# Two-layer cross-attention with bias key/value rows and a GELU MLP

A Trainium2 kernel in raw Bass, and a series of changes to it. Each change is traced through the code, then its result is given.

The kernel runs two cross-attention layers and a GELU MLP, each behind a layer norm, with all engines programmed as separate instruction streams. Pool splits weights, context and queries into high and low parts, and the tensor engine sums three partial products per term in PSUM. In each layer it goes through 56 row tiles: it forms logits in banks 0 to 2, the vector engine takes the row maximum, the scalar engine exponentiates, and transposed pieces pass through `TP` to the weighted context. The heads are then projected in pairs through `C_BANK` and summed in `Y_BANK`, and the MLP uses the same path with GELU. Counting semaphores, those in `started_by` each raised once by `INIT` on the producer's queue, order every hand-over between engines, and several buffers share SBUF addresses or PSUM banks over time.

## The inputs

The reference program's inputs, by name, type and shape:

~~~text
x: float32 [8, 56, 256]
ctx_2048: float32 [8, 1500, 256]
L0_xattn_ln1_scale: float32 [256]
L0_xattn_ln1_offset: float32 [256]
L0_xattn_wq1: float32 [256, 2048]
L0_xattn_bq1: float32 [2048]
L0_xattn_wk1: float32 [256, 2048]
L0_xattn_bk1: float32 [2048]
L0_xattn_wv1: float32 [256, 2048]
L0_xattn_bv1: float32 [2048]
L0_xattn_wo1: float32 [2048, 256]
L0_xattn_bo1: float32 [256]
L0_xattn_bias_k1: float32 [1, 1, 16, 128]
L0_xattn_bias_v1: float32 [1, 1, 16, 128]
L0_xattn_ln2_scale: float32 [256]
L0_xattn_ln2_offset: float32 [256]
L0_xattn_wq2: float32 [256, 2048]
L0_xattn_bq2: float32 [2048]
L0_xattn_wk2: float32 [256, 2048]
L0_xattn_bk2: float32 [2048]
L0_xattn_wv2: float32 [256, 2048]
L0_xattn_bv2: float32 [2048]
L0_xattn_wo2: float32 [2048, 256]
L0_xattn_bo2: float32 [256]
L0_xattn_bias_k2: float32 [1, 1, 16, 128]
L0_xattn_bias_v2: float32 [1, 1, 16, 128]
L0_xattn_ln_mlp_scale: float32 [256]
L0_xattn_ln_mlp_offset: float32 [256]
L0_xattn_w_fc1: float32 [256, 1024]
L0_xattn_b_fc1: float32 [1024]
L0_xattn_w_fc2: float32 [1024, 256]
L0_xattn_b_fc2: float32 [256]
~~~

## The kernel

This version passes the check below. Parts that the changes do not touch are left out, as marked.

~~~python
import concourse.bass as bass
from concourse import mybir
from contextlib import ExitStack
F32 = mybir.dt.float32
F32R = mybir.dt.float32r
ALU = mybir.AluOpType
ACT = mybir.ActivationFunctionType
X = mybir.AxisListType.X
ds = bass.ds
LAYERS, B, Q, D, H, K, T, F = 2, 8, 56, 256, 16, 128, 1500, 1024
P = 128
DC = D // P
ROWS = B * Q
RG = 4
RGP = ROWS // RG
FLAT = H * Q
TILES = FLAT // P
NT = B * TILES
CT = 125
NCT = T // CT
GRP = 4
NG = NCT // GRP
PIECES = 4
PCT = NCT // PIECES
PT_COLS = T // PIECES
BANK = 512
SPANS = [(0, BANK), (BANK, 2 * BANK), (2 * BANK, T)]
FT = F // P
QUADS = H // 4
JOBS_Q, JOBS_L = H, 2 * H
SCALE = float(K) ** -0.5
LN_EPS = 1e-5
HI, LO = 0, 1
TERMS = ((HI, HI), (HI, LO), (LO, HI))
COL_LN = 0
COL_BQ = COL_LN + 3 * 2 * DC
COL_BV = COL_BQ + LAYERS * H
COL_B1 = COL_BV + LAYERS * H
N_COLS = COL_B1 + FT
INIT = 1
LN_CHAIN = 8
EXTRA = 80
def build(nc, x_rows, ctx_nat, ctx_tr, weights, cols, out_bias, key_rows, head_rows, value_rows,
          ident_in, mask_in, lb_scratch, pb_scratch, out):
    stack = ExitStack()
    with stack:
        place_at = [(nc.sbuf_base + 63) // 64 * 64]
        def sb(name, shape, dtype):
            size = 4
            for n in shape[1:]:
                size *= n
            at = place_at[0]
            place_at[0] += (size + 31) // 32 * 32
            return nc.alloc_sbuf_tensor_at(name, shape, dtype, offset=at)
        def sem(name):
            return stack.enter_context(nc.semaphore(name))
# ... lines 57 to 98 left out
        N_TR, N_NAT = DC * 2 * T, NCT * 2 * D
# ... lines 100 to 115 left out
        place_at[0] = after_ln
        cs = [sb(f"cs{s}", [P, 2, ROWS], F32R) for s in range(2)]
        y_lo = [sb(f"y_lo{s}", [RGP, D], F32) for s in range(2)]
        pm = [sb(f"pm{s}", [EXTRA, ROWS], F32R) for s in range(2)]
        p80 = sb("p80", [EXTRA, ROWS], F32R)
        dv80 = sb("dv80", [EXTRA, K], F32R)
        pb_tiles = sb("pb_tiles", [NT, P], F32)
        oth_at = place_at[0]
        oth = [sb(f"oth{s}", [P, 2, DC, ROWS], F32R) for s in range(2)]
        assert place_at[0] <= end
        place_at[0] = oth_at
        g32 = [sb(f"g32_{s}", [P, ROWS], F32) for s in range(2)]
        assert place_at[0] <= end
        place_at[0] = qt_at
        hrow = sb("hrow", [H, 3, LAYERS, K], F32)
        vrow = sb("vrow", [EXTRA, 2, LAYERS, K], F32)
        hprod = sb("hprod", [H, LAYERS, K], F32)
        logits = stack.enter_context(nc.psum_tensor("logits", [P, 3 * BANK], F32))
        single = [stack.enter_context(nc.psum_tensor(f"bank{i}", [P, BANK], F32)) for i in range(3, 8)]
        bank = [logits[:, i * BANK:(i + 1) * BANK] for i in range(3)] + [t[:, :] for t in single]
        TP = [bank[3], bank[4], bank[7]]
        O_BANK, OT_BANK = bank[5], bank[6]
        LN_BANK = [bank[6], bank[7]]
        Q_BANK = [bank[3], bank[4]]
        QP_BANK = [[bank[5], bank[6]], [bank[0], bank[1]]]
        C_BANK = [bank[3], bank[4]]
        Y_BANK = [bank[0], bank[1], bank[2], bank[5]]
# ... lines 143 to 171 left out
        tp_mm, pt_hi, pt_lo = sem("tp_mm"), sem("pt_hi"), sem("pt_lo")
        pv_mm, onlo_ready, on_ready = sem("pv_mm"), sem("onlo_ready"), sem("on_ready")
        ot_mm, ot_out = sem("ot_mm"), sem("ot_out")
        pb_tr, pb_ready, pb_written, pb_in = sem("pb_tr"), sem("pb_ready"), sem("pb_written"), sem("pb_in")
        x80_step = sem("x80_step")
        pm_ready = [sem(f"pm_ready{s}") for s in range(2)]
        oth_hi = [sem(f"oth_hi{s}") for s in range(2)]
        oth_lo = [sem(f"oth_lo{s}") for s in range(2)]
        c_mm = [sem(f"c_mm{s}") for s in range(2)]
        c_hi = [sem(f"c_hi{s}") for s in range(2)]
        c_lo = [sem(f"c_lo{s}") for s in range(2)]
        g32_ready = [sem(f"g32_ready{s}") for s in range(2)]
        xb_ready, ylo_ready, xs_ready, x_ready = sem("xb_ready"), sem("ylo_ready"), sem("xs_ready"), sem("x_ready")
        out_written = sem("out_written")
        settled = sem("settled")
        N_CONSTS = 9
        def settle(eng):
            eng.sem_inc(settled, 1)
        started_by = {
            "pe": [*w_used, xt_mm, *q_mm, *qp_mm, lb_mm, lb_tr, s_mm, tp_mm, pv_mm, ot_mm, pb_tr, *c_mm],
            "act": [ln_sqrt, h_hi, *q_hi, *qp_out0, exp_done, pe_done, pt_hi, onlo_ready, ot_out, *oth_hi,
                    *c_hi, *g32_ready, ylo_ready],
            "dve": [x_ready, ln_stats, ln_aggr, ln_chain, xn_ready, h32_ready, h_lo, cq_ready, *gp_used, *q_lo,
                    *qp_out1, lb_rows_ready, lb_ready, mx_step, max_ready, den_ready, rden_ready, pn_ready,
                    pt_lo, on_ready, pb_ready, *oth_lo, *c_lo, xb_ready, xs_ready],
            "pool": [zeroed, setup_step, ctx_hi, ctx_lo, *w_hi, *w_lo, dk_step, *gp_ready, qs_hi, qs_lo,
                     x80_step, *pm_ready],
        }
        def start(eng, name):
            for counter in started_by[name]:
                eng.sem_inc(counter, INIT)
        qt_flat = qt[:].rearrange("p c b f -> p c (b f)")
        def head_rows_of(h):
            return qt[:, :, :, ds(h * Q, Q)]
        def ctx_tr_part(slot, half, part, lo, hi):
            at = (half * 2 + part) * T
            return ctx[:, ds(slot, 1), at + lo:at + hi].rearrange("p a t -> p (a t)")
        def ctx_nat_tile(slot, t, width):
            at = N_TR + t * 2 * D
            return ctx[0:CT, ds(slot, 1), at:at + width].rearrange("p a t -> p (a t)")
        def as_f32(ap):
            return ap.bitcast(F32)
        def batch_qrows(ap):
            return ap.rearrange("p (b q) -> p b q", b=B)
        block = stack.enter_context(nc.Block())
        @block.sync
        def _(sp):
            def load_weight(job, s, n):
                sp.wait_ge(w_lo[s], INIT + n)
                sp.dma_start(w_raw[s][:], weights[ds(job, 1)].rearrange("a p n -> (a p) n")).then_inc(w_in[s], 16)
            def load_piece(batch, n, p):
                sp.wait_ge(ctx_lo, INIT + 2 * n)
                sp.dma_start(nat_stage[:], ctx_nat[ds(batch, 1), ds(p, 1)].rearrange(
                    "a b t c d -> (a b t) c d")).then_inc(nat_in, 16)
                sp.dma_start(tr_stage[:], ctx_tr[ds(batch, 1), ds(p, 1)].rearrange(
                    "a b p c t -> (a b p) c t")).then_inc(tr_in, 16)
# ... lines 228 to 274 left out
        def _(pool):
            def split_weight(s, n):
                pool.wait_ge(w_in[s], (n + 1) * 16)
                pool.wait_ge(w_used[s], INIT + n)
                settle(pool)
                nc.gpsimd.tensor_copy(w[s][:, HI, :], w_raw[s][:]).then_inc(w_hi[s], 1)
                pool.wait_ge(w_hi[s], INIT + n + 1)
                settle(pool)
                nc.gpsimd.tensor_tensor(w[s][:, LO, :], w_raw[s][:], as_f32(w[s][:, HI, :]),
                                        ALU.subtract).then_inc(w_lo[s], 1)
            def split_piece(slot, n, p):
                at = p * (PCT * 2 * D)
# ... lines 287 to 291 left out
                settle(pool)
                nc.gpsimd.tensor_copy(nat[:, :, HI, :], nat_stage[:]).then_inc(ctx_hi, 1)
                pool.wait_ge(tr_in, n * 16 + 16)
                settle(pool)
                nc.gpsimd.tensor_copy(tr[:, :, HI, :], tr_stage[:]).then_inc(ctx_hi, 1)
                pool.wait_ge(ctx_hi, INIT + n * 2 + 2)
                settle(pool)
                nc.gpsimd.tensor_tensor(nat[:, :, LO, :], nat_stage[:], as_f32(nat[:, :, HI, :]),
                                        ALU.subtract).then_inc(ctx_lo, 1)
                nc.gpsimd.tensor_tensor(tr[:, :, LO, :], tr_stage[:], as_f32(tr[:, :, HI, :]),
                                        ALU.subtract).then_inc(ctx_lo, 1)
            def split_q(tile, n):
                src = qt_flat[:, :, ds(tile * P, P)]
                nc.gpsimd.tensor_copy(qs[:, HI], src).then_inc(qs_hi, 1)
                pool.wait_ge(qs_hi, INIT + n + 1)
                settle(pool)
                nc.gpsimd.tensor_tensor(qs[:, LO], src, as_f32(qs[:, HI]), ALU.subtract).then_inc(qs_lo, 1)
            start(pool, "pool")
            nc.gpsimd.memset(vrow[:], 0.0).then_inc(zeroed, 1)
            nc.gpsimd.memset(p80_raw[:], 0.0).then_inc(zeroed, 1)
            pool.wait_ge(consts_in, 16 * N_CONSTS)
            nc.gpsimd.tensor_tensor(dv[:], vrow[:, 0], vrow[:, 1], ALU.subtract).then_inc(setup_step, 1)
            nc.gpsimd.tensor_tensor(hprod[:], hrow[:, 0], hrow[:, 1], ALU.subtract).then_inc(setup_step, 1)
            pool.wait_ge(setup_step, INIT + 2)
            settle(pool)
            nc.gpsimd.tensor_tensor(hprod[:], hprod[:], hrow[:, 2], ALU.mult).then_inc(setup_step, 1)
            with pool.Fori(0, LAYERS) as l:
                pool.wait_ge(krow_in, l * 16 + 16)
                settle(pool)
                nc.gpsimd.tensor_tensor(key_row[:, 0], key_row[:, 0], key_row[:, 1],
                                        ALU.subtract).then_inc(dk_step, 1)
                pool.wait_ge(dk_step, INIT + l * 2 + 1)
                pool.wait_ge(x_ready, INIT + l * RG)
                settle(pool)
                nc.gpsimd.partition_broadcast(dk_all[:], key_row[:, 0], channels=P).then_inc(dk_step, 1)
                pool.wait_ge(dk_step, INIT + l * 2 + 2)
                settle(pool)
                with pool.Fori(0, QUADS) as quad:
                    for u in range(4):
                        s, n = u % 2, quad * 2 + u // 2
                        split_weight(s, l * 16 + n)
                        pool.wait_ge(gp_used[s], INIT + l * 8 + n)
                        settle(pool)
                        nc.gpsimd.tensor_tensor(
# ... lines 336 to 349 left out
                def next_q(tile):
                    pool.wait_ge(s_mm, INIT + (l * NT + tile + 2) * 3)
                    settle(pool)
                    split_q(tile + 2, l * NT + tile + 2)
                next_q(0)
                with pool.Fori(0, B - 1) as b:
                    pool.wait_ge(pv_mm, INIT + l * NT + b * TILES)
                    settle(pool)
                    for r in range(1, TILES + 1):
# ... lines 359 to 362 left out
                    next_q(tile)
                for s in range(2):
                    split_weight(s, l * 16 + 8)
                pool.wait_ge(pv_mm, INIT + (l + 1) * NT)
                settle(pool)
                dv_l = dv[:, ds(l, 1), :].rearrange("p a k -> p (a k)")
                nc.gpsimd.tensor_copy(dv80[:], dv_l).then_inc(x80_step, 1)
                pool.wait_ge(x80_step, INIT + l * 4 + 1)
                settle(pool)
                nc.gpsimd.tensor_tensor(dv80[32:64], dv_l[32:64], as_f32(dv80[32:64]),
                                        ALU.subtract).then_inc(x80_step, 1)
                pool.wait_ge(pb_in, l * 48 + 48)
                settle(pool)
                pool.wait_ge(x80_step, INIT + l * 4 + 2)
                settle(pool)
                raw = p80_raw[:].rearrange("p b q -> p (b q)")
                nc.gpsimd.tensor_copy(p80[:], raw).then_inc(x80_step, 1)
                pool.wait_ge(x80_step, INIT + l * 4 + 3)
                settle(pool)
                nc.gpsimd.tensor_tensor(p80[64:EXTRA], raw[64:EXTRA], as_f32(p80[64:EXTRA]),
                                        ALU.subtract).then_inc(x80_step, 1)
                pool.wait_ge(x80_step, INIT + l * 4 + 4)
                settle(pool)
                def mask_extra(h, s, n):
                    pool.wait_ge(c_mm[s], INIT + n)
                    settle(pool)
                    nc.gpsimd.tensor_tensor(pm[s][:], as_f32(p80[:]), mask[:, ds(h, 1)].to_broadcast([EXTRA, ROWS]),
                                            ALU.mult).then_inc(pm_ready[s], 1)
                for s in range(2):
                    mask_extra(s, s, l * 8)
# ... lines 393 to 404 left out
        def _(pe):
            mm = nc.tensor.matmul
            def norm_transposes(m):
                pe.wait_ge(xn_ready, INIT + m * RG + RG)
                for c in range(DC):
                    for g in range(RG):
                        last = nc.tensor.transpose(LN_BANK[c][:, g * RGP:(g + 1) * RGP],
                                                   xn[:, g, c * P:(c + 1) * P], ident[0:RGP, 0:RGP])
                    last.then_inc(xt_mm, 1)
            def project(out_bank, s, moving, more):
                for c in range(DC):
                    for a, m in TERMS:
                        last = mm(out_bank, w[s][:, a, c * P:(c + 1) * P], moving(m, c),
                                  start=(c == 0 and (a, m) == (HI, HI)),
                                  stop=(not more and c == DC - 1 and (a, m) == (LO, HI)))
                return last
            def queries(s, n, job):
                pe.wait_ge(w_lo[s], INIT + job + 1)
                pe.wait_ge(q_lo[s], INIT + n)
                project(Q_BANK[s][:, 0:ROWS], s, lambda m, c: ht[:, m, c, :], False).then_inc(q_mm[s], 1)
            def carried_queries(s, n):
                pe.wait_ge(q_lo[s], INIT + n + 1)
                pe.wait_ge(qp_out0[s], INIT + n)
                pe.wait_ge(qp_out1[s], INIT + n)
                for c in range(DC):
                    for a, m in TERMS:
                        last = mm(QP_BANK[s][c][:, 0:ROWS], w[s][:, a, D + c * P:D + (c + 1) * P], qh[s][:, m, :],
                                  start=(a, m) == (HI, HI), stop=(a, m) == (LO, HI))
                    last.then_inc(qp_mm[s] if c == 0 else w_used[s], 1)
            def exp_transposes(g, n):
                for j in range(GRP):
                    t = g * GRP + j
                    last = nc.tensor.transpose(TP[g][0:CT, j * P:(j + 1) * P], e[:, t * CT:(t + 1) * CT], ident[:])
                last.then_inc(tp_mm, 1)
            def logit_bank(k, slot):
                lo, hi = SPANS[k]
                terms = [(c, a, m) for c in range(DC) for a, m in TERMS]
                for c, a, m in terms:
                    last = mm(logits[:, lo:hi], qs[:, a, c, :], ctx_tr_part(slot, c, m, lo, hi),
                              start=(c, a, m) == terms[0], stop=(c, a, m) == terms[-1])
                last.then_inc(s_mm, 1)
# ... lines 446 to 456 left out
            def context_transposes(n):
                pe.wait_ge(on_ready, INIT + n + 1)
                pe.wait_ge(ot_out, INIT + n)
                for c in range(DC):
                    last = nc.tensor.transpose(OT_BANK[:, c * P:(c + 1) * P], on[:, c * P:(c + 1) * P], ident[:])
                last.then_inc(ot_mm, 1)
            def head_context(s, n, job, extra):
                pe.wait_ge(w_lo[s], INIT + job + 1)
                pe.wait_ge(c_lo[s], INIT + n)
                if extra:
                    pe.wait_ge(oth_lo[s], INIT + n + 1)
                    pe.wait_ge(pm_ready[s], INIT + n + 1)
                    project(C_BANK[s][:, 0:ROWS], s, lambda m, c: oth[s][:, m, c, :], True)
                    mm(C_BANK[s][:, 0:ROWS], dv80[:], pm[s][:], start=False, stop=True).then_inc(c_mm[s], 1)
                else:
                    project(C_BANK[s][:, 0:ROWS], s, lambda m, c: ht[:, m, c, :], False).then_inc(c_mm[s], 1)
            def output_rows(s, n, first, last_head):
                pe.wait_ge(c_lo[s], INIT + n + 1)
                for g in range(RG):
                    rows = slice(g * RGP, (g + 1) * RGP)
                    mm(Y_BANK[g][0:RGP, 0:2 * D], cs[s][:, HI, rows], w[s][:, :, D:2 * D],
                       start=first, stop=last_head, skip_group_check=True)
                    last = mm(Y_BANK[g][0:RGP, 0:D], cs[s][:, LO, rows], w[s][:, HI, D:2 * D],
                              start=False, stop=last_head, skip_group_check=True)
                last.then_inc(w_used[s], 1)
            def output_quad(n, job, extra, first, last_quad):
                for pair in range(2):
                    for s in range(2):
                        head_context(s, n + pair, job + pair, extra)
                    for s in range(2):
                        output_rows(s, n + pair, first and pair == 0 and s == 0, last_quad and pair == 1 and s == 1)
            start(pe, "pe")
            pe.wait_ge(consts_in, 16 * N_CONSTS)
            with pe.Fori(0, LAYERS) as l:
                norm_transposes(l)
                pe.wait_ge(h_lo, INIT + l * DC + DC)
                settle(pe)
                with pe.Fori(0, QUADS) as quad:
                    for pair in range(2):
                        for s in range(2):
                            queries(s, l * 8 + quad * 2 + pair, l * 16 + quad * 2 + pair)
                        for s in range(2):
                            carried_queries(s, l * 8 + quad * 2 + pair)
                for s in range(2):
                    pe.wait_ge(gp_used[s], INIT + l * 8 + 8)
                for c in range(DC):
                    last = mm(bank[7][0:H, 0:ROWS], g_cols[:, c, :], ht32[:, c, :], start=(c == 0), stop=(c == DC - 1))
                last.then_inc(lb_mm, 1)
                tiles = l * NT
                pe.wait_ge(qs_lo, INIT + tiles + 1)
                pe.wait_ge(ctx_lo, INIT + l * (2 * B * PIECES) + 2 * PIECES)
                for k in range(3):
                    logit_bank(k, 0)
                pe.wait_ge(lb_in, l * 16 + 16)
                settle(pe)
                nc.tensor.transpose(bank[6][:, 0:NT], lb_tiles[:], ident[0:NT, 0:NT]).then_inc(lb_tr, 1)
                def row_tile(tile, slot, next_slot, new_batch, has_next, has_before):
                    n = tiles + tile
                    pe.wait_ge(exp_done, INIT + n + 1)
                    pe.wait_ge(pt_lo, INIT + n * NG)
                    if has_next:
                        pe.wait_ge(qs_lo, INIT + n + 2)
                    if new_batch is not None:
                        pe.wait_ge(ctx_lo, INIT + l * (2 * B * PIECES) + new_batch * (2 * PIECES) + 2 * PIECES)
                    for k in range(NG):
                        exp_transposes(k, n)
                        if has_next:
                            logit_bank(k, next_slot)
                        if has_before and k == 0:
                            context_transposes(n - 1)
                    weighted_context(slot, n)
                row_tile(0, 0, 0, None, True, False)
                with pe.Fori(0, B - 1) as b:
                    for r in range(1, TILES + 1):
                        row_tile(b * TILES + r, (b + r // TILES) & 1, (b + (r + 1) // TILES) & 1,
                                 b + 1 if r == TILES - 1 else None, True, True)
                for r in range(1, TILES):
                    row_tile((B - 1) * TILES + r, (B - 1) & 1, (B - 1) & 1, None, r < TILES - 1, True)
                context_transposes(tiles + NT - 1)
                pe.wait_ge(pn_ready, INIT + tiles + NT)
                settle(pe)
                nc.tensor.transpose(bank[7][0:NT, 0:P], pn_extra[:], ident[:]).then_inc(pb_tr, 1)
                output_quad(l * 8, l * 16 + 8, True, True, False)
                with pe.Fori(1, QUADS - 1) as quad:
                    output_quad(l * 8 + quad * 2, l * 16 + quad * 2 + 8, True, False, False)
                output_quad(l * 8 + 6, l * 16 + 14, True, False, True)
            norm_transposes(LAYERS)
            pe.wait_ge(h_lo, INIT + LAYERS * DC + DC)
            output_quad(LAYERS * 8, LAYERS * 16, False, True, False)
            output_quad(LAYERS * 8 + 2, LAYERS * 16 + 2, False, False, True)
        @block.scalar
        def _(act):
            go = nc.scalar.activation
            def norm(m):
                act.wait_ge(ln_chain, INIT + m * LN_CHAIN + 1)
                go(ln_s[:], ln_v[:], ACT.Sqrt).then_inc(ln_sqrt, 1)
                for c in range(DC):
                    act.wait_ge(h32_ready, INIT + m * DC + c + 1)
                    go(ht[:, HI, c, :], ht32[:, c, :], ACT.Copy).then_inc(h_hi, 1)
            def exponentials(tile, n):
                at = ds(tile, 1)
                act.wait_ge(max_ready, INIT + n + 1)
                go(e[:, 0:T], logits[:, 0:T], ACT.Exp, bias=neg_max[:, at],
                   accum_out=row_sum[:, at]).then_inc(exp_done, 1)
                go(p_extra[:, at], lb[:, at], ACT.Exp, bias=neg_max[:, at]).then_inc(pe_done, 1)
            def transposed_context(tile, n):
                act.wait_ge(ot_mm, INIT + n + 1)
                go(qt_flat[:, :, ds(tile * P, P)], OT_BANK[:, 0:D].rearrange("p (c r) -> p c r", c=DC),
                   ACT.Copy).then_inc(ot_out, 1)
            def output_sum(m):
                for g in range(RG):
                    if g >= 2:
                        act.wait_ge(x_ready, INIT + m * RG + g - 1)
                    go(y_lo[g % 2][:], Y_BANK[g][0:RGP, D:2 * D], ACT.Copy).then_inc(ylo_ready, 1)
            start(act, "act")
            with act.Fori(0, LAYERS) as l:
                norm(l)
                with act.Fori(0, QUADS) as quad:
                    for pair in range(2):
                        n = l * 8 + quad * 2 + pair
                        for s in range(2):
                            act.wait_ge(q_mm[s], INIT + n + 1)
                            act.wait_ge(w_used[s], INIT + l * 16 + quad * 2 + pair)
                            go(qh[s][:, HI, :], Q_BANK[s][:, 0:ROWS], ACT.Identity,
                               bias=col[:, ds(l * H + quad * 4 + (COL_BQ + pair * 2 + s), 1)]).then_inc(q_hi[s], 1)
                        for s in range(2):
                            act.wait_ge(qp_mm[s], INIT + n + 1)
                            go(head_rows_of(quad * 4 + (pair * 2 + s))[:, 0], batch_qrows(QP_BANK[s][0][:, 0:ROWS]),
                               ACT.Copy, scale=SCALE).then_inc(qp_out0[s], 1)
                tiles = l * NT
                act.wait_ge(lb_ready, INIT + l + 1)
                exponentials(0, tiles)
                def row_tile(tile, has_next, has_before):
                    n = tiles + tile
                    for g in range(NG):
                        act.wait_ge(tp_mm, INIT + n * NG + g + 1)
                        go(pt[:, HI, g, :], TP[g][0:CT, :], ACT.Copy).then_inc(pt_hi, 1)
                        if g == 1 and has_before:
                            transposed_context(tile - 1, n - 1)
                    if has_next:
                        exponentials(tile + 1, n + 1)
                    act.wait_ge(pv_mm, INIT + n + 1)
                    act.wait_ge(rden_ready, INIT + n + 1)
                    act.wait_ge(on_ready, INIT + n)
                    go(on_lo[:], O_BANK[:, D:2 * D], ACT.Copy, scale=rden[:, ds(tile, 1)]).then_inc(onlo_ready, 1)
# ... lines 602 to 609 left out
                def split_hi(h, s, n):
                    act.wait_ge(c_mm[s], INIT + n)
                    go(oth[s][:, HI].rearrange("p c (b q) -> p c b q", b=B), head_rows_of(h),
                       ACT.Copy).then_inc(oth_hi[s], 1)
                def heads(quad_h, n, job, last_quad):
                    for u in range(4):
                        s, k = u % 2, u // 2
                        act.wait_ge(c_mm[s], INIT + n + k + 1)
                        act.wait_ge(w_used[s], INIT + job + k)
                        go(cs[s][:, HI, :], C_BANK[s][:, 0:ROWS], ACT.Identity,
                           bias=col[:, ds(l * H + quad_h + (COL_BV + u), 1)]).then_inc(c_hi[s], 1)
                        if not (last_quad and k == 1):
                            split_hi(quad_h + (u + 2), s, n + k + 1)
# ... lines 623 to 625 left out
                    heads(quad * 4, l * 8 + quad * 2, l * 16 + quad * 2 + 8, False)
                heads(4 * (QUADS - 1), l * 8 + 6, l * 16 + 14, True)
                for s in range(2):
                    act.wait_ge(w_used[s], INIT + l * 16 + 16)
                output_sum(l)
            norm(LAYERS)
            with act.Fori(0, FT // 4) as quad:
                for pair in range(2):
                    n = quad * 2 + (16 + pair)
                    for s in range(2):
                        act.wait_ge(c_mm[s], INIT + n + 1)
                        act.wait_ge(c_lo[s], INIT + n)
                        go(g32[s][:], C_BANK[s][:, 0:ROWS], ACT.Gelu,
                           bias=col[:, ds(quad * 4 + (COL_B1 + pair * 2 + s), 1)]).then_inc(g32_ready[s], 1)
                    for s in range(2):
                        act.wait_ge(g32_ready[s], INIT + quad * 2 + (pair + 1))
                        act.wait_ge(w_used[s], INIT + quad * 2 + (LAYERS * 16 + pair))
                        go(cs[s][:, HI, :], g32[s][:], ACT.Copy).then_inc(c_hi[s], 1)
            for s in range(2):
                act.wait_ge(w_used[s], INIT + LAYERS * 16 + FT // 2)
            output_sum(LAYERS)
        @block.vector
        def _(dve):
            V = nc.vector
            def norm(m):
                base = m * LN_CHAIN
                dve.wait_ge(x_ready, INIT + m * RG)
                for g in range(RG):
                    V.bn_stats(ln_stat[:, g, :], xres[:, g, :]).then_inc(ln_stats, 1)
                for g in range(RG):
                    dve.wait_ge(ln_stats, INIT + m * RG + g + 1)
                    settle(dve)
                    V.bn_aggr(ln_mv[:, g, :], ln_stat[:, g, :]).then_inc(ln_aggr, 1)
                dve.wait_ge(ln_aggr, INIT + m * RG + RG)
                V.tensor_scalar(ln_v[:], ln_mv[:, :, 1], LN_EPS, None, ALU.add).then_inc(ln_chain, 1)
                dve.wait_ge(ln_sqrt, INIT + m + 1)
                V.reciprocal(ln_y[:], ln_s[:]).then_inc(ln_chain, 1)
                dve.wait_ge(ln_chain, INIT + base + 2)
                V.scalar_tensor_tensor(ln_t[:], ln_v[:], -0.5, ln_y[:], ALU.mult, ALU.mult).then_inc(ln_chain, 1)
                dve.wait_ge(ln_chain, INIT + base + 3)
                V.tensor_tensor(ln_u[:], ln_t[:], ln_y[:], ALU.mult).then_inc(ln_chain, 1)
                dve.wait_ge(ln_chain, INIT + base + 4)
                V.scalar_tensor_tensor(ln_r[:], ln_u[:], 1.5, ln_y[:], ALU.add, ALU.mult).then_inc(ln_chain, 1)
                dve.wait_ge(ln_chain, INIT + base + 5)
                for g in range(RG):
                    V.tensor_scalar(xn[:, g, :], xres[:, g, :], ln_mv[:, g, 0:1], ln_r[:, g:g + 1],
                                    ALU.subtract, ALU.mult).then_inc(xn_ready, 1)
                dve.wait_ge(xn_ready, INIT + m * RG + RG)
                for g in range(RG):
                    last = V.tensor_tensor(xres[:, g, :], xres[:, g, :], bo[:, ds(m, 1), :].rearrange(
                        "p a d -> p (a d)"), ALU.add)
                    last.then_inc(ln_chain if g < 3 else xb_ready, 1)
                for c in range(DC):
                    dve.wait_ge(xt_mm, INIT + m * DC + c + 1)
                    at = m * (2 * DC) + (COL_LN + c)
                    V.tensor_scalar(ht32[:, c, :], LN_BANK[c][:, 0:ROWS], col[:, ds(at, 1)], col[:, ds(at + DC, 1)],
                                    ALU.mult, ALU.add).then_inc(h32_ready, 1)
                for c in range(DC):
                    dve.wait_ge(h_hi, INIT + m * DC + c + 1)
                    V.tensor_tensor(ht[:, LO, c, :], ht32[:, c, :], as_f32(ht[:, HI, c, :]),
                                    ALU.subtract).then_inc(h_lo, 1)
            def bank_max(k, n):
                dve.wait_ge(s_mm, INIT + n * 3 + k + 1)
                lo, hi = SPANS[k]
                V.tensor_reduce(mx[:, k:k + 1], logits[:, lo:hi], X, ALU.max).then_inc(mx_step, 1)
            def part_max(tile, n):
                dve.wait_ge(mx_step, INIT + n * 4 + 2)
                V.tensor_scalar(mx[:, 3:4], mx[:, 0:1], mx[:, 1:2], lb[:, ds(tile, 1)],
                                ALU.max, ALU.max).then_inc(mx_step, 1)
            def row_max(tile, n):
                dve.wait_ge(mx_step, INIT + n * 4 + 4)
                V.tensor_scalar(neg_max[:, ds(tile, 1)], mx[:, 2:3], mx[:, 3:4], -1.0,
                                ALU.max, ALU.mult).then_inc(max_ready, 1)
            def denominators(tile, n):
                at = ds(tile, 1)
                dve.wait_ge(exp_done, INIT + n + 1)
                dve.wait_ge(pe_done, INIT + n + 1)
                V.tensor_tensor(den[:, at], row_sum[:, at], p_extra[:, at], ALU.add).then_inc(den_ready, 1)
                dve.wait_ge(den_ready, INIT + n + 1)
                V.reciprocal(rden[:, at], den[:, at]).then_inc(rden_ready, 1)
                dve.wait_ge(rden_ready, INIT + n + 1)
                V.tensor_tensor(pn_extra[:, at], p_extra[:, at], rden[:, at], ALU.mult).then_inc(pn_ready, 1)
            def output_sum(m):
                dve.wait_ge(xb_ready, INIT + m + 1)
                for g in range(RG):
                    dve.wait_ge(ylo_ready, INIT + m * RG + g + 1)
                    V.tensor_tensor(xres[:, g, :], Y_BANK[g][0:RGP, 0:D], xres[:, g, :], ALU.add).then_inc(xs_ready, 1)
                    dve.wait_ge(xs_ready, INIT + m * RG + g + 1)
                    V.tensor_tensor(xres[:, g, :], xres[:, g, :], y_lo[g % 2][:], ALU.add).then_inc(x_ready, 1)
            start(dve, "dve")
            dve.wait_ge(consts_in, 16 * N_CONSTS)
            dve.wait_ge(setup_step, INIT + 3)
            V.tensor_reduce(cq[:], hprod[:], X, ALU.add).then_inc(cq_ready, 1)
            with dve.Fori(0, LAYERS) as l:
                norm(l)
                with dve.Fori(0, QUADS) as quad:
                    for pair in range(2):
                        n = l * 8 + quad * 2 + pair
                        for s in range(2):
                            h = pair * 2 + s
                            dve.wait_ge(q_hi[s], INIT + n + 1)
                            V.scalar_tensor_tensor(qh[s][:, LO, :], Q_BANK[s][:, 0:ROWS],
                                                   col[:, ds(l * H + quad * 4 + (COL_BQ + h), 1)],
                                                   as_f32(qh[s][:, HI, :]), ALU.add, ALU.subtract).then_inc(q_lo[s], 1)
                        for s in range(2):
                            dve.wait_ge(gp_ready[s], INIT + n + 1)
                            V.tensor_reduce(g_cols[:, :, ds(quad * 4 + (pair * 2 + s), 1)], g_prod[s][:],
                                            X, ALU.add).then_inc(gp_used[s], 1)
                        for s in range(2):
                            dve.wait_ge(w_used[s], INIT + l * 16 + quad * 2 + (pair + 1))
                            V.tensor_scalar(head_rows_of(quad * 4 + (pair * 2 + s))[:, 1],
                                            batch_qrows(QP_BANK[s][1][:, 0:ROWS]), SCALE, None,
                                            ALU.mult).then_inc(qp_out1[s], 1)
                dve.wait_ge(lb_mm, INIT + l + 1)
                dve.wait_ge(cq_ready, INIT + 1)
                V.tensor_scalar(lb_rows[:], batch_qrows(bank[7][0:H, 0:ROWS]), cq[:, ds(l, 1)], SCALE,
# ... lines 742 to 751 left out
                def row_tile(tile, has_next):
                    n = tiles + tile
                    for g in range(NG):
                        dve.wait_ge(pt_hi, INIT + n * NG + g + 1)
                        V.tensor_tensor(pt[:, LO, g, :], TP[g][0:CT, :], as_f32(pt[:, HI, g, :]),
                                        ALU.subtract).then_inc(pt_lo, 1)
                        if has_next:
                            bank_max(g, n + 1)
                            if g == 1:
                                part_max(tile + 1, n + 1)
                    if has_next:
                        row_max(tile + 1, n + 1)
                    denominators(tile, n)
                    dve.wait_ge(onlo_ready, INIT + n + 1)
                    dve.wait_ge(ot_mm, INIT + n)
                    V.scalar_tensor_tensor(on[:], O_BANK[:, 0:D], rden[:, ds(tile, 1)], on_lo[:],
                                           ALU.mult, ALU.add).then_inc(on_ready, 1)
# ... lines 769 to 776 left out
                def split_lo(h, s, n):
                    dve.wait_ge(oth_hi[s], INIT + n + 1)
                    V.tensor_tensor(oth[s][:, LO].rearrange("p c (b q) -> p c b q", b=B), head_rows_of(h),
                                    as_f32(oth[s][:, HI]).rearrange("p c (b q) -> p c b q", b=B),
                                    ALU.subtract).then_inc(oth_lo[s], 1)
                def heads(quad_h, n, last_quad):
                    for u in range(4):
                        s, k = u % 2, u // 2
                        dve.wait_ge(c_hi[s], INIT + n + k + 1)
                        V.scalar_tensor_tensor(cs[s][:, LO, :], C_BANK[s][:, 0:ROWS],
                                               col[:, ds(l * H + quad_h + (COL_BV + u), 1)],
                                               as_f32(cs[s][:, HI, :]), ALU.add, ALU.subtract).then_inc(c_lo[s], 1)
                        if not (last_quad and k == 1):
                            split_lo(quad_h + (u + 2), s, n + k + 1)
                for s in range(2):
                    split_lo(s, s, l * 8)
                with dve.Fori(0, QUADS - 1) as quad:
                    heads(quad * 4, l * 8 + quad * 2, False)
                heads(4 * (QUADS - 1), l * 8 + 6, True)
                output_sum(l)
            norm(LAYERS)
            with dve.Fori(0, FT // 4) as quad:
                for pair in range(2):
                    n = quad * 2 + (16 + pair)
                    for s in range(2):
                        dve.wait_ge(c_hi[s], INIT + n + 1)
                        V.tensor_tensor(cs[s][:, LO, :], g32[s][:], as_f32(cs[s][:, HI, :]),
                                        ALU.subtract).then_inc(c_lo[s], 1)
            output_sum(LAYERS)
def kernel(**inputs):
    import numpy as np
    import concourse.bacc as bacc
    from concourse.bass_utils import run_bass_kernel_spmd as run
    a = {k.removeprefix("L0_xattn_"): np.asarray(v) for k, v in inputs.items()}
    def both(name):
        return np.stack([a[f"{name}1"], a[f"{name}2"]])
    def wide(wm):
        return wm.reshape(DC, P, -1, P).transpose(2, 1, 0, 3).reshape(-1, P, D)
    def pack(first, second):
        return np.concatenate([first, second], axis=2)
    tiles = []
    for n in "12":
        tiles.append(pack(wide(a["wq" + n]), a["wk" + n].reshape(D, H, K).transpose(1, 2, 0)))
        tiles.append(pack(wide(a["wv" + n]), a["wo" + n].reshape(H, K, D)))
    tiles.append(pack(wide(a["w_fc1"]), a["w_fc2"].reshape(FT, P, D)))
    norms = [a[n + part].reshape(DC, P) for n in ("ln1", "ln2", "ln_mlp") for part in ("_scale", "_offset")]
    cols = np.concatenate([*norms, both("bq").reshape(-1, P), both("bv").reshape(-1, P),
                           a["b_fc1"].reshape(FT, P)]).T
    bias_k, bias_v = both("bias_k").reshape(LAYERS, H, K), both("bias_v").reshape(LAYERS, H, K)
    bk, bv, bq = (both(n).reshape(LAYERS, H, K) for n in ("bk", "bv", "bq"))
    ctx_in = a["ctx_2048"]
    mask = np.zeros((EXTRA, H), np.float32)
    for g in range(3):
        mask[32 * g:32 * g + H] = np.eye(H, dtype=np.float32)
    arrays = {
        "x_rows": a["x"].reshape(RG, RGP, D).transpose(1, 0, 2),
        "ctx_nat": ctx_in.reshape(B, PIECES, PCT, CT, D).transpose(0, 1, 3, 2, 4),
        "ctx_tr": ctx_in.reshape(B, PIECES, PT_COLS, DC, P).transpose(0, 1, 4, 3, 2),
        "weights": np.concatenate(tiles),
        "cols": cols,
        "out_bias": np.stack([a["bo1"], a["bo2"], a["b_fc2"]]),
        "key_rows": np.stack([bias_k, bk], axis=1).reshape(LAYERS, 2, H * K),
        "head_rows": np.stack([bias_k, bk, bq]).transpose(2, 0, 1, 3),
        "value_rows": np.stack([bias_v, bv]).transpose(2, 0, 1, 3),
        "ident_in": np.eye(P, dtype=np.float32),
        "mask_in": mask,
    }
    arrays = {k: np.ascontiguousarray(v) for k, v in arrays.items()}
    nc = bacc.Bacc("TRN2", target_bir_lowering=False, num_devices=1)
    aps = {k: nc.dram_tensor(k, v.shape, F32, kind="ExternalInput").ap() for k, v in arrays.items()}
    for k in ("lb_scratch", "pb_scratch"):
        aps[k] = nc.dram_tensor(k, (B * FLAT,), F32, kind="Internal").ap()
    out = nc.dram_tensor("out_rows", (RGP, RG, D), F32, kind="ExternalOutput").ap()
    build(nc, **aps, out=out)
    got = run(nc, [arrays], core_ids=[0]).results[0]["out_rows"]
    return got.transpose(1, 0, 2).reshape(B, Q, D)
~~~

## The check

Each version is built for the chip and then run in the instruction-level simulator with its race detector on. The run must end, and the outputs must be finite and agree with the reference within bounds. A version can fail by a data race (a PSUM bank conflict among them), a semaphore race, a deadlock, NaN or inf, wrong values, a read of memory that it has not written, or a refusal by the build. The simulator fills memory that was never written with NaN and refuses most reads of bytes that still belong to an earlier tile.

## Change 1, to the kernel above

This one passes the check and is taken as given; some later changes start from it.

~~~diff
--- before.py
+++ after.py
@@ -181,6 +181,8 @@
         c_hi = [sem(f"c_hi{s}") for s in range(2)]
         c_lo = [sem(f"c_lo{s}") for s in range(2)]
         g32_ready = [sem(f"g32_ready{s}") for s in range(2)]
+        erf_ready = [sem(f"erf_ready{s}") for s in range(2)]
+        g2_ready = [sem(f"g2_ready{s}") for s in range(2)]
         xb_ready, ylo_ready, xs_ready, x_ready = sem("xb_ready"), sem("ylo_ready"), sem("xs_ready"), sem("x_ready")
         out_written = sem("out_written")
         settled = sem("settled")
@@ -190,10 +192,10 @@
         started_by = {
             "pe": [*w_used, xt_mm, *q_mm, *qp_mm, lb_mm, lb_tr, s_mm, tp_mm, pv_mm, ot_mm, pb_tr, *c_mm],
             "act": [ln_sqrt, h_hi, *q_hi, *qp_out0, exp_done, pe_done, pt_hi, onlo_ready, ot_out, *oth_hi,
-                    *c_hi, *g32_ready, ylo_ready],
+                    *c_hi, *g32_ready, *erf_ready, ylo_ready],
             "dve": [x_ready, ln_stats, ln_aggr, ln_chain, xn_ready, h32_ready, h_lo, cq_ready, *gp_used, *q_lo,
                     *qp_out1, lb_rows_ready, lb_ready, mx_step, max_ready, den_ready, rden_ready, pn_ready,
-                    pt_lo, on_ready, pb_ready, *oth_lo, *c_lo, xb_ready, xs_ready],
+                    pt_lo, on_ready, pb_ready, *oth_lo, *c_lo, *g2_ready, xb_ready, xs_ready],
             "pool": [zeroed, setup_step, ctx_hi, ctx_lo, *w_hi, *w_lo, dk_step, *gp_ready, qs_hi, qs_lo,
                      x80_step, *pm_ready],
         }
~~~

## Change 2, on top of change 1

~~~diff
--- before.py
+++ after.py
@@ -125,6 +125,8 @@
         assert place_at[0] <= end
         place_at[0] = oth_at
         g32 = [sb(f"g32_{s}", [P, ROWS], F32) for s in range(2)]
+        erf = [sb(f"erf{s}", [P, ROWS], F32) for s in range(2)]
+        g2 = [sb(f"g2_{s}", [P, ROWS], F32) for s in range(2)]
         assert place_at[0] <= end
         place_at[0] = qt_at
         hrow = sb("hrow", [H, 3, LAYERS, K], F32)
@@ -375,8 +377,6 @@
                                         ALU.subtract).then_inc(x80_step, 1)
                 pool.wait_ge(pb_in, l * 48 + 48)
                 settle(pool)
-                pool.wait_ge(x80_step, INIT + l * 4 + 2)
-                settle(pool)
                 raw = p80_raw[:].rearrange("p b q -> p (b q)")
                 nc.gpsimd.tensor_copy(p80[:], raw).then_inc(x80_step, 1)
                 pool.wait_ge(x80_step, INIT + l * 4 + 3)
@@ -637,12 +637,14 @@
                     for s in range(2):
                         act.wait_ge(c_mm[s], INIT + n + 1)
                         act.wait_ge(c_lo[s], INIT + n)
-                        go(g32[s][:], C_BANK[s][:, 0:ROWS], ACT.Gelu,
+                        go(g32[s][:], C_BANK[s][:, 0:ROWS], ACT.Identity,
                            bias=col[:, ds(quad * 4 + (COL_B1 + pair * 2 + s), 1)]).then_inc(g32_ready[s], 1)
+                        act.wait_ge(g32_ready[s], INIT + quad * 2 + (pair + 1))
+                        go(erf[s][:], g32[s][:], ACT.Erf, scale=0.5 ** 0.5).then_inc(erf_ready[s], 1)
                     for s in range(2):
-                        act.wait_ge(g32_ready[s], INIT + quad * 2 + (pair + 1))
+                        act.wait_ge(g2_ready[s], INIT + quad * 2 + (pair + 1))
                         act.wait_ge(w_used[s], INIT + quad * 2 + (LAYERS * 16 + pair))
-                        go(cs[s][:, HI, :], g32[s][:], ACT.Copy).then_inc(c_hi[s], 1)
+                        go(cs[s][:, HI, :], g2[s][:], ACT.Copy, scale=0.5).then_inc(c_hi[s], 1)
             for s in range(2):
                 act.wait_ge(w_used[s], INIT + LAYERS * 16 + FT // 2)
             output_sum(LAYERS)
@@ -801,9 +803,13 @@
                 for pair in range(2):
                     n = quad * 2 + (16 + pair)
                     for s in range(2):
+                        dve.wait_ge(erf_ready[s], INIT + quad * 2 + (pair + 1))
+                        V.scalar_tensor_tensor(g2[s][:], erf[s][:], 1.0, g32[s][:], ALU.add,
+                                               ALU.mult).then_inc(g2_ready[s], 1)
+                    for s in range(2):
                         dve.wait_ge(c_hi[s], INIT + n + 1)
-                        V.tensor_tensor(cs[s][:, LO, :], g32[s][:], as_f32(cs[s][:, HI, :]),
-                                        ALU.subtract).then_inc(c_lo[s], 1)
+                        V.scalar_tensor_tensor(cs[s][:, LO, :], g2[s][:], 0.5, as_f32(cs[s][:, HI, :]),
+                                               ALU.mult, ALU.subtract).then_inc(c_lo[s], 1)
             output_sum(LAYERS)
 def kernel(**inputs):
     import numpy as np
~~~

The change computes GELU from `Erf` through new buffers `erf` and `g2`, and removes the pool's `x80_step` wait and `settle` before the `p80` copy. Two things are to be checked: whether each write of `erf` and `g2` follows the last read of the bytes it replaces, `oth` included, and whether `x80_step` increments remain ordered so that each later wait identifies completed `dv80` and `p80` writes.

One `oth` slot takes 2·2·448·4 = 7168 bytes a partition, and each new buffer 448·4 = 1792. `g32` and `erf` cover `oth[0]`, and `g2` the first half of `oth[1]`. The scalar engine's first write waits for `c_mm[s]` at `INIT + 17`, an MLP matmul; matmuls complete in program order, so all reads of `oth` are over. Later rounds wait for `c_lo[s]` of the round before. This place holds.

The subtract into `dv80[32:64]` makes the second `x80_step` increment of the layer. After it stand only `pool.wait_ge(pb_in, l * 48 + 48)`, which counts DMA completions, and a `settle` that waits for nothing. Then `nc.gpsimd.tensor_copy(p80[:], raw)` covers partitions 0 to 79.

The Trainium skill's GPSIMD page says that consecutive Pool instructions are no barrier between Q7 cores. Counted from each instruction's first partition, core 0 serves partitions 32–47 in the subtract and core 2 serves them in the copy. Core 2 has no share of the subtract, so it can begin while core 0 is still reading there. The buffers differ, but two cores use the same sixteen partitions unordered, which is a data race.

Verdict: it fails with a data race.

Result: the version failed with a data race.

~~~text
RaceCondition: Serialization hazard (Pool instruction with Q7 core 0 reading SBUF partitions 32-47 then Pool instruction with Q7 core 2 reading SBUF partitions 32-47): the earlier instruction is Pool instruction #311 and engine Pool is only synchronized with Pool instructions through #310 when the current instruction issues; two Q7 cores both reading, or both writing, the same 16 SBUF partitions at the same time can corrupt data and hang the Pool engine (seen on trn2 hardware). Make the Pool engine wait for the earlier instruction's completion before it issues the current one.
Earlier instruction:
I-1171 :  PL TensorTensor out=[dt.float32r@dv80_105_set+4096:[[128, 32], [1, 128]]] in=[dt.float32@dv_73_set:R[Pool_tmp_1176][[256, 32], [1, 128]], dt.float32@dv80_105_set+4096:[[128, 32], [1, 128]]] op=AluOpType.subtract  update:S[x80_step]++1
[cut]
~~~

## Change 3, on top of change 1

~~~diff
--- before.py
+++ after.py
@@ -125,6 +125,8 @@
         assert place_at[0] <= end
         place_at[0] = oth_at
         g32 = [sb(f"g32_{s}", [P, ROWS], F32) for s in range(2)]
+        erf = [sb(f"erf{s}", [P, ROWS], F32) for s in range(2)]
+        g2 = [sb(f"g2_{s}", [P, ROWS], F32) for s in range(2)]
         assert place_at[0] <= end
         place_at[0] = qt_at
         hrow = sb("hrow", [H, 3, LAYERS, K], F32)
@@ -637,12 +639,14 @@
                     for s in range(2):
                         act.wait_ge(c_mm[s], INIT + n + 1)
                         act.wait_ge(c_lo[s], INIT + n)
-                        go(g32[s][:], C_BANK[s][:, 0:ROWS], ACT.Gelu,
+                        go(g32[s][:], C_BANK[s][:, 0:ROWS], ACT.Identity,
                            bias=col[:, ds(quad * 4 + (COL_B1 + pair * 2 + s), 1)]).then_inc(g32_ready[s], 1)
+                        act.wait_ge(g32_ready[s], INIT + quad * 2 + (pair + 1))
+                        go(erf[s][:], g32[s][:], ACT.Erf, scale=0.5 ** 0.5).then_inc(erf_ready[s], 1)
                     for s in range(2):
-                        act.wait_ge(g32_ready[s], INIT + quad * 2 + (pair + 1))
+                        act.wait_ge(g2_ready[s], INIT + quad * 2 + (pair + 1))
                         act.wait_ge(w_used[s], INIT + quad * 2 + (LAYERS * 16 + pair))
-                        go(cs[s][:, HI, :], g32[s][:], ACT.Copy).then_inc(c_hi[s], 1)
+                        go(cs[s][:, HI, :], g2[s][:], ACT.Copy, scale=0.5).then_inc(c_hi[s], 1)
             for s in range(2):
                 act.wait_ge(w_used[s], INIT + LAYERS * 16 + FT // 2)
             output_sum(LAYERS)
@@ -801,9 +805,13 @@
                 for pair in range(2):
                     n = quad * 2 + (16 + pair)
                     for s in range(2):
+                        dve.wait_ge(erf_ready[s], INIT + quad * 2 + (pair + 1))
+                        V.scalar_tensor_tensor(g2[s][:], erf[s][:], 1.0, g32[s][:], ALU.add,
+                                               ALU.mult).then_inc(g2_ready[s], 1)
+                    for s in range(2):
                         dve.wait_ge(c_hi[s], INIT + n + 1)
-                        V.tensor_tensor(cs[s][:, LO, :], g32[s][:], as_f32(cs[s][:, HI, :]),
-                                        ALU.subtract).then_inc(c_lo[s], 1)
+                        V.scalar_tensor_tensor(cs[s][:, LO, :], g2[s][:], 0.5, as_f32(cs[s][:, HI, :]),
+                                               ALU.mult, ALU.subtract).then_inc(c_lo[s], 1)
             output_sum(LAYERS)
 def kernel(**inputs):
     import numpy as np
~~~

The change replaces the `Gelu` activation by Identity, `Erf` and two vector operations that pass through new buffers `erf` and `g2` placed over `oth`. Two things are to be checked: whether every write of `g32`, `erf` and `g2` follows all reads of the bytes it replaces, and whether the waits on `g32_ready`, `erf_ready`, `g2_ready` and `c_hi` form an order without a cycle.

The six buffers take 6·1792 = 10752 bytes of the 14336 that the two `oth` slots occupy. The first `g32` write waits for `c_mm[s]` at `INIT + 17`, raised by an MLP matmul, and matmuls complete in program order, so every tensor-engine read of `oth` is done. In round `n`, `act.wait_ge(c_lo[s], INIT + n)` precedes the writes of `g32` and `erf`. That `c_lo` increment came after `c_hi`, and `c_hi` after `g2_ready`, so the reads of `g32`, `erf` and `g2` in the round before have ended. The new `g2` write waits on `erf_ready`, which lies behind the same `c_lo` wait. No live byte is replaced.

Within a round the chain is `c_mm`, `g32_ready`, `erf_ready`, `g2_ready`, `c_hi`, `c_lo`. Scalar issues Identity and `Erf` for both slots before its first `g2_ready` wait, and vector issues both `g2` writes before its first `c_hi` wait. The `w_used` wait asks only for the previous round's output rows.

Each new counter rises once per slot in each of the four rounds, against thresholds `INIT + 1` to `INIT + 4`. The order has no cycle, and 0.5·x·(1 + erf(x/√2)) is GELU.

Verdict: it passes the check.

Result: the version passed the check.

## Change 4, on top of change 3

~~~diff
--- before.py
+++ after.py
@@ -191,19 +191,13 @@
         N_CONSTS = 9
         def settle(eng):
             eng.sem_inc(settled, 1)
-        started_by = {
-            "pe": [*w_used, xt_mm, *q_mm, *qp_mm, lb_mm, lb_tr, s_mm, tp_mm, pv_mm, ot_mm, pb_tr, *c_mm],
-            "act": [ln_sqrt, h_hi, *q_hi, *qp_out0, exp_done, pe_done, pt_hi, onlo_ready, ot_out, *oth_hi,
-                    *c_hi, *g32_ready, *erf_ready, ylo_ready],
-            "dve": [x_ready, ln_stats, ln_aggr, ln_chain, xn_ready, h32_ready, h_lo, cq_ready, *gp_used, *q_lo,
-                    *qp_out1, lb_rows_ready, lb_ready, mx_step, max_ready, den_ready, rden_ready, pn_ready,
-                    pt_lo, on_ready, pb_ready, *oth_lo, *c_lo, *g2_ready, xb_ready, xs_ready],
-            "pool": [zeroed, setup_step, ctx_hi, ctx_lo, *w_hi, *w_lo, dk_step, *gp_ready, qs_hi, qs_lo,
-                     x80_step, *pm_ready],
-        }
-        def start(eng, name):
-            for counter in started_by[name]:
-                eng.sem_inc(counter, INIT)
+        counted = [zeroed, setup_step, cq_ready, ctx_hi, ctx_lo, *w_hi, *w_lo, *w_used, dk_step, *gp_ready, *gp_used,
+                   ln_stats, ln_aggr, ln_chain, ln_sqrt, xn_ready, xt_mm, h32_ready, h_hi, h_lo, *q_mm, *q_hi,
+                   *q_lo, *qp_mm, *qp_out0, *qp_out1, lb_mm, lb_rows_ready, lb_tr, lb_ready, qs_hi, qs_lo, s_mm,
+                   mx_step, max_ready, exp_done, pe_done, den_ready, rden_ready, pn_ready, tp_mm, pt_hi, pt_lo,
+                   pv_mm, onlo_ready, on_ready, ot_mm, ot_out, pb_tr, pb_ready, x80_step, *pm_ready, *oth_hi,
+                   *oth_lo, *c_mm, *c_hi, *c_lo, *g32_ready, *erf_ready, *g2_ready, xb_ready, ylo_ready,
+                   xs_ready, x_ready]
         qt_flat = qt[:].rearrange("p c b f -> p c (b f)")
         def head_rows_of(h):
             return qt[:, :, :, ds(h * Q, Q)]
@@ -310,7 +304,6 @@
                 pool.wait_ge(qs_hi, INIT + n + 1)
                 settle(pool)
                 nc.gpsimd.tensor_tensor(qs[:, LO], src, as_f32(qs[:, HI]), ALU.subtract).then_inc(qs_lo, 1)
-            start(pool, "pool")
             nc.gpsimd.memset(vrow[:], 0.0).then_inc(zeroed, 1)
             nc.gpsimd.memset(p80_raw[:], 0.0).then_inc(zeroed, 1)
             pool.wait_ge(consts_in, 16 * N_CONSTS)
@@ -376,8 +369,6 @@
                 nc.gpsimd.tensor_tensor(dv80[32:64], dv_l[32:64], as_f32(dv80[32:64]),
                                         ALU.subtract).then_inc(x80_step, 1)
                 pool.wait_ge(pb_in, l * 48 + 48)
-                settle(pool)
-                pool.wait_ge(x80_step, INIT + l * 4 + 2)
                 settle(pool)
                 raw = p80_raw[:].rearrange("p b q -> p (b q)")
                 nc.gpsimd.tensor_copy(p80[:], raw).then_inc(x80_step, 1)
@@ -489,7 +480,8 @@
                         head_context(s, n + pair, job + pair, extra)
                     for s in range(2):
                         output_rows(s, n + pair, first and pair == 0 and s == 0, last_quad and pair == 1 and s == 1)
-            start(pe, "pe")
+            for counter in counted[::2]:
+                pe.sem_inc(counter, INIT)
             pe.wait_ge(consts_in, 16 * N_CONSTS)
             with pe.Fori(0, LAYERS) as l:
                 norm_transposes(l)
@@ -538,7 +530,6 @@
                     row_tile((B - 1) * TILES + r, (B - 1) & 1, (B - 1) & 1, None, r < TILES - 1, True)
                 context_transposes(tiles + NT - 1)
                 pe.wait_ge(pn_ready, INIT + tiles + NT)
-                settle(pe)
                 nc.tensor.transpose(bank[7][0:NT, 0:P], pn_extra[:], ident[:]).then_inc(pb_tr, 1)
                 output_quad(l * 8, l * 16 + 8, True, True, False)
                 with pe.Fori(1, QUADS - 1) as quad:
@@ -572,7 +563,8 @@
                     if g >= 2:
                         act.wait_ge(x_ready, INIT + m * RG + g - 1)
                     go(y_lo[g % 2][:], Y_BANK[g][0:RGP, D:2 * D], ACT.Copy).then_inc(ylo_ready, 1)
-            start(act, "act")
+            for counter in counted[1::2]:
+                act.sem_inc(counter, INIT)
             with act.Fori(0, LAYERS) as l:
                 norm(l)
                 with act.Fori(0, QUADS) as quad:
@@ -718,7 +710,6 @@
                     V.tensor_tensor(xres[:, g, :], Y_BANK[g][0:RGP, 0:D], xres[:, g, :], ALU.add).then_inc(xs_ready, 1)
                     dve.wait_ge(xs_ready, INIT + m * RG + g + 1)
                     V.tensor_tensor(xres[:, g, :], xres[:, g, :], y_lo[g % 2][:], ALU.add).then_inc(x_ready, 1)
-            start(dve, "dve")
             dve.wait_ge(consts_in, 16 * N_CONSTS)
             dve.wait_ge(setup_step, INIT + 3)
             V.tensor_reduce(cq[:], hprod[:], X, ALU.add).then_inc(cq_ready, 1)
~~~

The change moves the `INIT` increments of all counters to the tensor and scalar engines through `counted`, and removes an `x80_step` wait and two `settle` calls. Two things are to be checked: whether each counter's `INIT` increment is ordered against its producer's increments and the waits on it, and whether `x80_step` increments for `dv80` and `p80` stay ordered without the wait.

In `counted`, `ln_stats` is entry 16, so `counted[::2]` puts its `INIT` on the tensor engine. Its other increments come from the four `V.bn_stats(...)` of `norm`, issued back to back on the vector engine. Before them that engine waits for `consts_in`, for `setup_step` and for `x_ready`. The last two are entries 1 and 83, both raised by the scalar engine, so nothing orders the tensor engine's `INIT` before the `bn_stats` increments.

The first `dve.wait_ge(ln_stats, INIT + m * RG + g + 1)` asks for 2. The tensor engine's 1 and the first `bn_stats` reach it; so do the first two `bn_stats` without the tensor engine. The count no longer names one set of completed instructions, which is a semaphore race. Data on a chip would not be harmed here, since a value of 2 includes the first `bn_stats` either way.

At the second place, the subtract on `dv80[32:64]` and the copy into `p80` lose the `x80_step` wait between them. Q7 cores are not held together across Pool instructions, so partitions 32–47 can be in use by two cores. Pool reaches that line only after `pv_mm` counts all 56 tiles, long after the first norm, so the semaphore race is met first.

Verdict: it fails with a semaphore race.

Result: the version failed with a semaphore race.

~~~text
SemaphoreRace: DVE (I-4454) waits for semaphore $122 ln_stats >= 2, which can be met by PE (I-1376) (incremented it to 1), DVE (I-4447) (incremented it to 2) and also by DVE (I-4447) (incremented it to 2), DVE (I-4448) (incremented it to 3), DVE (I-4449) (incremented it to 4), DVE (I-4450) (incremented it to 5): on hardware the wait may pass after either.
~~~
